# A change to a kernel

A Trainium2 kernel in raw Bass. Each change is traced through the code before it is run; then its result is given, and at the end why.

## The inputs

The reference program's inputs, by name, type and shape:

~~~text
L0_attn_a_hidden_states: float32 [16, 1024, 256]
L0_attn_a_w_qkv: float32 [768, 256]
L0_attn_a_b_qkv: float32 [768]
L0_attn_b_Wq: float32 [256, 256]
L0_attn_b_Wk: float32 [256, 256]
L0_attn_b_Wv: float32 [256, 256]
L0_attn_b_Wo: float32 [256, 256]
L0_attn_b_lambda_q1: float32 [8]
L0_attn_b_lambda_k1: float32 [8]
L0_attn_b_lambda_q2: float32 [8]
L0_attn_b_lambda_k2: float32 [8]
L0_attn_b_subln_g: float32 [16]
L0_ffn_cn_w1: float32 [256, 256]
L0_ffn_cn_b1: float32 [256]
L0_ffn_cn_w2: float32 [256, 128]
L0_ffn_cn_b2: float32 [128]
L0_ffn_cn_w3: float32 [128, 64]
L0_ffn_cn_b3: float32 [64]
L0_ffn_cn_w4: float32 [64, 1]
L0_ffn_cn_b4: float32 [1]
L0_ffn_gc_w1: float32 [256, 128]
L0_ffn_gc_b1: float32 [128]
L0_ffn_gc_w2: float32 [128, 64]
L0_ffn_gc_b2: float32 [64]
L0_ffn_gc_w3: float32 [64, 1]
L0_ffn_gc_b3: float32 [1]
L0_ffn_adaptive_range: float32 [1]
~~~

## The kernel

This version passes the check below. Parts that the changes do not touch are left out, as marked.

~~~python
from contextlib import ExitStack
import concourse.bass as bass
from concourse import mybir
F32 = mybir.dt.float32
BF16 = mybir.dt.bfloat16
ALU = mybir.AluOpType
ACT = mybir.ActivationFunctionType
AX = mybir.AxisListType
P = 128
N, D = 1024, 256
T = N // P
C = D // P
HALF = 512
NB = N // HALF
EPS = 1e-5
LB = 32
LH = 16
LD = D // LH
LC = LH // C
RB = N // LD
DH = 32
DD = 8
DP = DD // 2
VH = DH // 2
VW = 32
G = 4
NG = DH // G
SLOTS = 3
PARTS = 3
Q_ROWS = [(0, 0, 1), (1, 0, 1), (2, 0, 2), (4, 1, 2)]
K_ROWS = [(0, 0, 3), (3, 0, 2), (5, 0, 1)]
PAD = 72
KQ = PAD
KM = PAD + PARTS
LAMBDA_INIT = 0.8 - 0.6 * 2.718281828459045 ** (-0.3 * 12)
def build(nc, a, out, scratch):
    B = a["x"].shape[0]
    with ExitStack() as ctx:
        def sb(name, shape, dt=F32):
            return ctx.enter_context(nc.sbuf_tensor(name, shape, dt))
        sems = []
        def sem(name):
            s = ctx.enter_context(nc.semaphore(name))
            sems.append(s)
            return s
        ps = ctx.enter_context(nc.psum_tensor("ps", [P, 8, HALF], F32))
# ... lines 47 to 78 left out
        ident = sb("ident", [P, P])
# ... lines 80 to 85 left out
        nhalf = sb("nhalf", [P, T * VH])
# ... lines 87 to 90 left out
        nlam = sb("nlam", [P, 1])
        lt = sb("lt", [P, 8])
        big = sb("big", [P, 2 * G * N])
        tail = sb("tail", [P, NG * N])
        qop = sb("qop", [P, SLOTS, G, N], BF16)
        kop = sb("kop", [P, SLOTS, G, N], BF16)
        spare = sb("spare", [P, PARTS * N])
# ... lines 98 to 100 left out
        mbuf = sb("mbuf", [P, 768])
# ... lines 102 to 108 left out
        s_w = sem("s_w")
        s_c = sem("s_c")
# ... lines 111 to 116 left out
        s_x0 = sem("s_x0")
        def tokens(ap, b, t0, t1):
            return ap[bass.ds(b, 1), t0 * P:t1 * P, :].rearrange("b (t p) d -> p (b t) d", p=P)
        with nc.Block() as block:
            @block.sync
            def _(sp):
                sp.dma_start(xin[:, :, :], tokens(a["x"], 0, 0, T)).then_inc(s_x0, 16)
                for dst, src in loads:
                    full = tuple(slice(None) for _ in src.shape)
                    sp.dma_start(dst[full], src).then_inc(s_w, 16)
# ... lines 127 to 129 left out
            def _(pool):
                pool.memset(nhalf[:, :], -0.5)
                pool.memset(qop[:, :, :, :], 0.0).then_inc(s_c, 1)
                pool.memset(kop[:, :, :, :], 1.0).then_inc(s_c, 1)
                pool.wait_ge(s_c, 2)
                pool.memset(kop[0:64, :, :, :], 0.0).then_inc(s_c, 1)
# ... lines 136 to 138 left out
                pool.memset(vp[:, :, :, LD:LD + 1], 1.0).then_inc(s_c, 1)
                pool.wait_ge(s_c, 5)
            s_v0, s_lam = sem("s_v0"), sem("s_lam")
            @block.vector
            def _(v):
# ... lines 144 to 158 left out
                link(v.tensor_scalar(gain[:, :], gain[:, :], 1.0 - LAMBDA_INIT, None, ALU.mult))
                for c in range(C):
                    link(v.tensor_scalar(wo[:, c, :], wo[:, c, :], gain[:, c:c + 1], None, ALU.mult))
                link(v.tensor_tensor(lamv[:, 0, :], lamv[:, 0, :], lamv[:, 1, :], ALU.mult))
                link(v.tensor_tensor(lamv[:, 2, :], lamv[:, 2, :], lamv[:, 3, :], ALU.mult))
                link(v.tensor_reduce(lt[:, 0:1], lamv[:, 0, :], AX.X, ALU.add))
                link(v.tensor_reduce(lt[:, 1:2], lamv[:, 2, :], AX.X, ALU.add))
# ... lines 166 to 169 left out
        s_v1 = sem("s_v1")
        with nc.Block() as block:
            @block.vector
            def _(v):
# ... lines 174 to 176 left out
                v.tensor_scalar(nlam[:, :], lt[:, 4:5], -LAMBDA_INIT, None, ALU.add).then_inc(s_v1, 1)
                v.wait_ge(s_v1, 2)
            @block.gpsimd
            def _(pool):
                pool.wait_ge(s_w, 16 * len(loads))
                pool.memset(kop[64:P, :, :, :], 0.0).then_inc(s_c, 1)
                pool.wait_ge(s_c, 6)
            @block.sync
            def _(sp):
                sp.wait_ge(s_c, 6)
                sp.dma_start(kop[PAD:KM, :, :, :], a["minus"]).then_inc(s_w, 16)
                sp.wait_ge(s_w, 16 * len(loads) + 16)
        def layernorm(tag, x=x):
            s_st, s_mv, s_rs, s_h, s_tp = (sem(f"{tag}_{n}") for n in ("st", "mv", "rs", "h", "tp"))
            with nc.Block() as block:
                @block.vector
                def _(v):
# ... lines 194 to 199 left out
                    v.tensor_scalar(rstd[:, :], mv[:, :, 1], EPS, None, ALU.add).then_inc(s_rs, 1)
                    v.wait_ge(s_rs, 2)
                    for t in range(T):
                        v.tensor_scalar(h[:, t, :], x[:, t, :], mv[:, t, 0:1], rstd[:, t:t + 1],
                                        ALU.subtract, ALU.mult).then_inc(s_h, 1)
                    for n in range(NB):
                        v.wait_ge(s_tp, (T // NB) * (n + 1))
                        v.tensor_copy(hT[:, 1, n * HALF:(n + 1) * HALF], ps[:, NB + n, :])
                @block.gpsimd
                def _(pool):
                    pool.wait_ge(s_rs, 1)
                    pool.tensor_tensor(rstd[:, :], rstd[:, :], nhalf[:, 0:T], ALU.pow).then_inc(s_rs, 1)
                @block.tensor
                def _(pe):
                    for t in range(T):
                        pe.wait_ge(s_h, t + 1)
                        for c in range(C):
                            at = (t % 4) * P
                            mm = pe.transpose(ps[:, c * NB + t // 4, at:at + P], h[:, t, c * P:(c + 1) * P],
                                              ident[:, :])
                        mm.then_inc(s_tp, 1)
                @block.scalar
                def _(act):
                    for n in range(NB):
                        act.wait_ge(s_tp, (T // NB) * (n + 1))
                        act.copy(hT[:, 0, n * HALF:(n + 1) * HALF], ps[:, n, :])
        def local_attention():
            qkT = big[:, 0:4 * N].rearrange("p (m n) -> p m n", m=4)
            vz = big[:, 4 * N:8 * N].rearrange("p (t h w) -> p t h w", t=T, w=2 * LD)
            vze = big[:, 4 * N:8 * N].rearrange("p (t j e s d) -> p t j e s d", t=T, e=2, s=2, d=LD)
            PT = [tail[:, 2 * N * i:2 * N * (i + 1)].rearrange("p (h n) -> p h n", h=LH) for i in range(2)]
            hw = h[:, :, :].rearrange("p t d -> p (t d)")
            kx = [w[:, i * N:(i + 1) * N].rearrange("p (h n) -> p h n", h=LC)
                  for w in (tail[:, 4 * N:6 * N], hw) for i in range(C)]
            o3 = 6 * N
            sd = [tail[:, o3 + i * HALF:o3 + (i + 1) * HALF].rearrange("p (h n) -> p h n", h=LH) for i in range(2)]
            o4 = o3 + 2 * HALF
            pr = [tail[:, o4 + i * HALF:o4 + (i + 1) * HALF].rearrange("p (h n) -> p h n", h=LH) for i in range(2)]
            mx, zs, rz = (mbuf[:, i * T * LH:(i + 1) * T * LH].rearrange("p (t h) -> p t h", t=T) for i in range(3))
            s_qk = sem("la_qk")
            s_qke = sem("la_qke")
            s_val = sem("la_val")
            s_z = sem("la_z")
            with nc.Block() as block:
                @block.tensor
                def _(pe):
                    for m in range(4):
                        for n in range(NB):
                            for c in range(C):
                                mm = pe.matmul(ps[:, m * NB + n, :], w_qkv[:, c, m * P:(m + 1) * P],
                                               hT[:, c, n * HALF:(n + 1) * HALF], start=c == 0, stop=c == C - 1)
                        mm.then_inc(s_qk, 1)
                    for t in range(T):
                        pe.wait_ge(s_qke, t // 4 + 1)
                        for c in range(C):
                            mm = pe.matmul(ps[:, t // 2, (t % 2) * D:(t % 2 + 1) * D], hT[:, c, t * P:(t + 1) * P],
                                           w_qkv[:, c, 2 * D:3 * D], start=c == 0, stop=c == C - 1)
                        mm.then_inc(s_val, 1)
# ... lines 258 to 264 left out
                def _(v):
                    v.wait_ge(s_z, 1)
                    bias = b_v[:, :].rearrange("p (j e d) -> p j e d", e=2, d=LD)
                    for t in range(0, T, 2):
                        v.wait_ge(s_val, t + 2)
                        src = ps[:, t // 2, :].rearrange("p (t j e d) -> p t j e d", t=2, e=2, d=LD)
                        for i in range(2):
                            for e in range(2):
                                v.tensor_tensor(vze[:, t + i, :, e, e, :], src[:, i, :, e, :], bias[:, :, e, :], ALU.add)
                @block.gpsimd
                def _(pool):
                    pool.memset(big[:, 4 * N:8 * N], 0.0).then_inc(s_z, 1)
                    for i in range(2):
                        pool.memset(PT[i], 0.0)
            s_kx, s_sc, s_mx, s_sd = sem("la_kx"), sem("la_sc"), sem("la_mx"), sem("la_sd")
            s_pr, s_zs, s_rz, s_nm = sem("la_pr"), sem("la_zs"), sem("la_rz"), sem("la_nm")
            s_tr, s_pv, s_pa, s_o, s_x = sem("la_tr"), sem("la_pv"), sem("la_pa"), sem("la_o"), sem("la_x")
            s_rg = sem("la_rg")
            BLK = P // LB
            BY_ACT = BLK - 1
            with nc.Block() as block:
                @block.gpsimd
                def _(pool):
                    for t in range(T):
                        for c in range(C):
# ... lines 290 to 292 left out
                            pool.tensor_tensor(kx[i % len(kx)], qkT[:, 2 + c, t * P:(t + 1) * P][:, None, :].to_broadcast([P, LC, P]),
                                               hmask[:, :, None].to_broadcast([P, LC, P]), ALU.mult).then_inc(s_kx, 1)
                @block.tensor
                def _(pe):
                    def scores(t):
                        if t >= 2:
                            pe.wait_ge(s_sd, t - 1)
                        for c in range(C):
                            pe.wait_ge(s_kx, C * t + c + 1)
                            for b in range(BLK):
                                r = slice(b * LB, (b + 1) * LB)
                                mm = pe.matmul(ps[r, t % 2, c * 256:(c + 1) * 256],
# ... lines 305 to 307 left out
                            mm.then_inc(s_sc, 1)
                    def values(t):
# ... lines 310 to 313 left out
                        for c in range(C):
                            for e in range(2):
                                for j in range(4):
                                    i = LC * c + 2 * j + e
                                    mm = pe.matmul(ps[32 * j:32 * (j + 1), 2 + t % 2, c * P:(c + 1) * P],
                                                   vz[:, t, i, :], PT[t % 2][:, i, :], start=e == 0, stop=e == 1,
                                                   skip_group_check=True)
                        mm.then_inc(s_o, 1)
# ... lines 322 to 327 left out
                    pick = ident[:, :].rearrange("p (h e d) -> p e h d", e=2, d=LD)
                    for c in range(C):
                        by = hT[:, c, :].rearrange("p (r i) -> p i r", i=LD)
                        for i in range(LD):
                            for e in range(2):
                                at = (i % 8) * 64
                                mm = pe.matmul(ps[e * RB:(e + 1) * RB, 4 + 2 * c + i // 8, at:at + 64], by[:, i, :],
                                               pick[:, e], start=True, stop=True)
                            if i % 8 == 7:
                                mm.then_inc(s_rg, 1)
                @block.vector
                def _(v):
                    def shift(t):
                        v.wait_ge(s_sc, C * (t + 1))
                        s3 = ps[:, t % 2, :].rearrange("p (h n) -> p h n", h=LH)
                        v.tensor_reduce(mx[:, t, :], s3, AX.X, ALU.max).then_inc(s_mx, 1)
                        v.wait_ge(s_mx, t + 1)
                        v.tensor_tensor(sd[t % 2], s3, mx[:, t, :][:, :, None].to_broadcast([P, LH, LB]),
                                        ALU.subtract).then_inc(s_sd, 1)
                    def turn(t):
                        v.wait_ge(s_pr, t + 1)
                        v.tensor_reduce(zs[:, t, :], pr[t % 2], AX.X, ALU.add).then_inc(s_zs, 1)
                        v.wait_ge(s_zs, t + 1)
                        v.reciprocal(rz[:, t, :], zs[:, t, :]).then_inc(s_rz, 1)
                        v.wait_ge(s_rz, t + 1)
                        v.tensor_tensor(sd[t % 2], pr[t % 2], rz[:, t, :][:, :, None].to_broadcast([P, LH, LB]),
                                        ALU.mult).then_inc(s_nm, 1)
                        v.wait_ge(s_nm, t + 1)
                        v.transpose(pr[t % 2], sd[t % 2]).then_inc(s_tr, 1)
                        v.wait_ge(s_tr, t + 1)
                        if t >= 2:
                            v.wait_ge(s_o, t - 1)
                        r = slice(BY_ACT * LB, P)
                        v.tensor_copy(PT[t % 2][r, :, r], pr[t % 2][r]).then_inc(s_pv, 1)
                    for t in range(T + 1):
                        if t < T:
                            shift(t)
                        if t >= 1:
                            turn(t - 1)
                    for k in range(2 * C):
                        c, i0 = k // 2, (k % 2) * 8
                        v.wait_ge(s_rg, k + 1)
                        xv, xi = (y[:, 4 * c:4 * c + 4, i0 * LD:(i0 + 8) * LD].rearrange("p h (i d) -> p h i d", d=LD)
                                  for y in (x, xin))
                        v.tensor_tensor(xv, xi, ps[:, 4 + k, :].rearrange("p (i h d) -> p h i d", i=8, d=LD), ALU.add)
                @block.scalar
                def _(act):
                    def exponentials(t):
# ... lines 376 to 379 left out
                        act.activation(pr[t % 2], sd[t % 2], ACT.Exp, scale=LD ** -0.5).then_inc(s_pr, 1)
                    def place(t):
# ... lines 382 to 384 left out
                        for b in range(BY_ACT):
                            r = slice(b * LB, (b + 1) * LB)
                            act.copy(PT[t % 2][r, :, r], pr[t % 2][r]).then_inc(s_pa, 1)
                    def keep(t):
                        act.wait_ge(s_o, t + 1)
                        act.copy(hT[:, :, t * P:(t + 1) * P],
                                 ps[:, 2 + t % 2, 0:D].rearrange("p (c n) -> p c n", c=C)).then_inc(s_x, 1)
# ... lines 392 to 398 left out
        def ffn(tag, b=None):
            U = big[:, 0:2 * N].rearrange("p (m n) -> p m n", m=C)
            V = big[:, 2 * N:4 * N].rearrange("p (m n) -> p m n", m=C)
            pre = big[:, 4 * N:6 * N].rearrange("p (m n) -> p m n", m=C)
            tmp = big[:, 6 * N:8 * N].rearrange("p (m n) -> p m n", m=C)
            ah = big[:, 6 * N:8 * N].rearrange("p (t d) -> p t d", t=T)
            a1 = tail[:, 0:2 * N].rearrange("p (m n) -> p m n", m=C)
            a2 = tail[:, 2 * N:3 * N]
            a3 = tail[0:64, 3 * N:4 * N]
            th = [tail[:, 4 * N:5 * N], tail[:, 5 * N:6 * N]]
            sm = tail[:, 7 * N:8 * N]
# ... lines 410 to 418 left out
            s_l1, s_eu, s_ev = sem(f"{tag}_l1"), sem(f"{tag}_eu"), sem(f"{tag}_ev")
            s_gm, s_g, s_ga = sem(f"{tag}_gm"), sem(f"{tag}_g"), sem(f"{tag}_ga")
            s_a1, s_l2, s_a2 = sem(f"{tag}_a1"), sem(f"{tag}_l2"), sem(f"{tag}_a2")
            s_l3, s_a3, s_l4, s_th = sem(f"{tag}_l3"), sem(f"{tag}_a3"), sem(f"{tag}_l4"), sem(f"{tag}_th")
            s_cc, s_vb, s_pre = sem(f"{tag}_cc"), sem(f"{tag}_vb"), sem(f"{tag}_pre")
            s_v, s_bv, s_p, s_ah, s_f = (sem(f"{tag}_{n}") for n in ("v", "bv", "p", "ah", "f"))
            s_xt, s_in, s_out = (sem(f"{tag}_{n}") for n in ("xt", "in", "out"))
            CYCLES = 3
            def half(n):
                return slice(n * HALF, (n + 1) * HALF)
            with nc.Block() as block:
                @block.tensor
                def _(pe):
                    for n in range(NB):
                        for k, w in enumerate((w1, w1t)):
                            for m in range(C):
                                for c in range(C):
                                    mm = pe.matmul(ps[:, 4 * k + m * NB + n, :], w[:, c, m * P:(m + 1) * P],
                                                   hT[:, c, half(n)], start=c == 0, stop=c == C - 1)
                                mm.then_inc(s_l1, 1)
                    for i in range(CYCLES):
                        for n in range(NB):
                            pe.wait_ge(s_a1, C * (NB * i + n + 1))
                            pe.wait_ge(s_eu, C * NB)
                            for c in range(C):
                                mm = pe.matmul(ps[:, n, :], w2[:, c, :], a1[:, c, half(n)], start=c == 0,
                                               stop=c == C - 1)
                            mm.then_inc(s_l2, 1)
                        if i == 0:
                            pe.wait_ge(s_gm, 1)
                            pe.wait_ge(s_ev, C * NB)
                            for c in range(C):
                                mm = pe.matmul(ps[:, 7, 0:1], g1[:, c, :], gm[:, c:c + 1], start=c == 0,
                                               stop=c == C - 1)
                            mm.then_inc(s_g, 1)
# ... lines 454 to 462 left out
                        for n in range(NB):
# ... lines 464 to 469 left out
                            for t in range(4 * n, 4 * n + 4):
                                mm = pe.matmul(ps[:, 6, 8 * i + t:8 * i + t + 1], a3[:, t * P:(t + 1) * P], w4[:, :],
                                               start=True, stop=True)
                            mm.then_inc(s_bv, 1)
                @block.scalar
                def _(act):
                    for n in range(NB):
                        for m in range(C):
# ... lines 478 to 480 left out
                            act.copy(U[:, m, half(n)], ps[:, NB * m + n, :]).then_inc(s_eu, 1)
                    for i in range(CYCLES):
# ... lines 483 to 485 left out
                        if i == 0:
                            act.wait_ge(s_g, 1)
                            act.activation(ga, ps[:, 7, 0:1], ACT.Gelu, bias=c1[:, 0:1], scale=1.0 / N).then_inc(s_ga, 1)
# ... lines 489 to 514 left out
                def _(v):
# ... lines 516 to 520 left out
                    v.tensor_reduce(gm, hT[:, :, :], AX.X, ALU.add).then_inc(s_gm, 1)
# ... lines 522 to 528 left out
                    link(v.tensor_tensor(gk, gt, k7[:, :], ALU.mult))
                    link(v.tensor_scalar(base, gk, 0.1, None, ALU.add))
                    def both(ap):
                        return ap[:, None, :].to_broadcast([P, C, HALF])
                    for n in range(NB):
                        v.wait_ge(s_th, n + 1)
                        link(v.tensor_scalar(th[0][:, half(n)], th[0][:, half(n)], k3[:, 0:1], base, ALU.mult, ALU.add))
                        link(v.tensor_tensor(tmp[:, :, half(n)], V[:, :, half(n)], both(th[0][:, half(n)]), ALU.mult))
                        v.tensor_tensor(pre[:, :, half(n)], U[:, :, half(n)], tmp[:, :, half(n)],
                                        ALU.add).then_inc(s_pre, 1)
                    v.wait_ge(s_pre, NB)
                    for n in range(NB):
                        v.wait_ge(s_th, NB + n + 1)
                        v.tensor_scalar(th[1][:, half(n)], th[1][:, half(n)], k3[:, 0:1], base, ALU.mult,
                                        ALU.add).then_inc(s_cc, 1)
                        v.wait_ge(s_cc, n + 1)
                        link(v.tensor_tensor(tmp[:, 0, half(n)], th[0][:, half(n)], th[1][:, half(n)], ALU.mult))
                        link(v.tensor_scalar(tmp[:, 0, half(n)], tmp[:, 0, half(n)], -1.0, 1.0, ALU.mult, ALU.add))
                        v.wait_ge(s_a1, C * (NB + n + 1))
                        link(v.tensor_tensor(pre[:, :, half(n)], U[:, :, half(n)], both(tmp[:, 0, half(n)]), ALU.mult))
                        v.wait_ge(s_vb, NB * (n + 1))
                        v.tensor_tensor(pre[:, :, half(n)], pre[:, :, half(n)], V[:, :, half(n)],
                                        ALU.add).then_inc(s_pre, 1)
                    v.wait_ge(s_th, NB * (CYCLES - 1) + 1)
                    link(v.tensor_scalar(ck, tz, k3[:, 0:1], base, ALU.mult, ALU.add))
                    ck1, ck2, ck3 = (ck[:, 8 * i:8 * i + 8] for i in range(3))
                    link(v.tensor_tensor(s1, ck1, ck2, ALU.mult))
                    link(v.tensor_scalar(s2, s1, -1.0, 1.0, ALU.mult, ALU.add))
                    link(v.tensor_tensor(s3, ck1, ck2, ALU.add))
                    link(v.tensor_tensor(s4, s3, ck3, ALU.mult))
                    v.tensor_tensor(s5, s2, s4, ALU.subtract).then_inc(s_f, 1)
                    link(v.tensor_tensor(s6, s2, ck3, ALU.mult))
                    link(v.tensor_tensor(s7, s6, s3, ALU.add))
                    link(v.tensor_scalar(s8, s7, -1.0, None, ALU.mult))
                    Q = D // 4
                    for t in range(T):
                        for k, (src, f) in enumerate(((2, s7), (3, s8), (0, s8), (1, s7))):
                            v.scalar_tensor_tensor(out=x[:, t, k * Q:(k + 1) * Q], in0=h[:, t, src * Q:(src + 1) * Q],
                                                   scalar=f[:, t:t + 1], in1=x[:, t, k * Q:(k + 1) * Q],
                                                   op0=ALU.mult, op1=ALU.add).then_inc(s_p, 1)
                @block.gpsimd
                def _(pool):
                    for n in range(NB):
                        pool.wait_ge(s_cc, n + 1)
                        pool.tensor_tensor(tmp[:, 1, half(n)], th[0][:, half(n)], th[1][:, half(n)],
                                           ALU.add).then_inc(s_vb, 1)
                        pool.wait_ge(s_vb, NB * n + 1)
                        pool.tensor_tensor(V[:, :, half(n)], V[:, :, half(n)],
                                           tmp[:, 1, half(n)][:, None, :].to_broadcast([P, C, HALF]),
                                           ALU.mult).then_inc(s_vb, 1)
                    for t in range(T):
                        pool.wait_ge(s_ah, t + 1)
                        pool.wait_ge(s_p, 4 * t + 4)
                        pool.tensor_tensor(x[:, t, :], x[:, t, :], ah[:, t, :], ALU.add).then_inc(s_xt, 1)
                if b is not None:
# ... lines 584 to 591 left out
        def diff_project():
            rt = [big[:, i * N:(i + 1) * N] for i in range(8)]
            s_pj, s_rm = sem("dp_pj"), sem("dp_rm")
            s_ra, s_c1, s_r1, s_c2, s_c3, s_wr = ([sem(f"dp_{n}{c}") for c in range(2)]
                                                 for n in ("ra", "c1", "r1", "c2", "c3", "wr"))
            with nc.Block() as block:
                @block.tensor
                def _(pe):
                    for u, w in enumerate((wq, wk)):
                        for m in range(C):
                            for n in range(NB):
                                for c in range(C):
                                    mm = pe.matmul(ps[:, 4 * u + m * NB + n, :], w[:, c, m * P:(m + 1) * P],
                                                   hT[:, c, n * HALF:(n + 1) * HALF], start=c == 0, stop=c == C - 1)
                            mm.then_inc(s_pj, 1)
                def rotated(eng, u, c):
# ... lines 608 to 610 left out
                    eng.tensor_tensor(rt[4 + c], rt[2 * c], rt[2 * c + 1],
                                      ALU.subtract if c == 0 else ALU.add).then_inc(s_ra[c], 1)
# ... lines 613 to 621 left out
                def _(v):
                    def multiply(u):
# ... lines 624 to 626 left out
                        for i, (m, tab) in enumerate(((0, cosT), (0, sinT), (1, sinT), (1, cosT))):
                            v.wait_ge(s_pj, C * u + m + 1)
                            src = ps[:, 4 * u + NB * m:4 * u + NB * m + NB, :].rearrange("p b n -> p (b n)")
                            v.tensor_tensor(rt[(0, 2, 1, 3)[i]], src, tab[:, :], ALU.mult).then_inc(s_rm, 1)
# ... lines 631 to 644 left out
                @block.scalar
                def _(act):
                    for u in range(2):
                        for c in range(2):
                            act.wait_ge(s_ra[c], u + 1)
                            if u:
                                act.wait_ge(s_wr[c], 16)
                            act.copy(parts[:, c, 0, :], rt[4 + c]).then_inc(s_c1[c], 1)
                        for c in range(2):
                            act.wait_ge(s_r1[c], u + 1)
                            act.copy(parts[:, c, 1, :], rt[6 + c]).then_inc(s_c2[c], 1)
                @block.sync
                def _(sp):
                    for u in range(2):
                        for c in range(2):
                            sp.wait_ge(s_c3[c], u + 1)
                            sp.dma_start(scratch[u, :, c].rearrange("a r n -> r a n"),
# ... lines 662 to 670 stand in the diff
            s_mr = sem("da_mr")
            s_mf = sem("da_mf")
            s_mc = sem("da_mc")
            s_mt, s_mts = sem("da_mt"), sem("da_mts")
            s_sc, s_ex, s_pv, s_oe = sem("da_sc"), sem("da_ex"), sem("da_pv"), sem("da_oe")
            DMAS = len(Q_ROWS) + len(K_ROWS)
            STEPS = G * T
            LAST = NG * STEPS
            AHEAD = STEPS + 8
            TURN = 3
# ... lines 681 to 687 stand in the diff
            def at(e, after):
                m = e + AHEAD - after
                return m // STEPS if m % STEPS == STEPS - 1 and 0 <= m < LAST else None
            def tile_due(e):
                k = e - G - 1
                return k // G if k % G == 0 and 0 <= k < LAST else None
            s_vj = sem("da_vj")
            s_ve = sem("da_ve")
            VB = (0, 1, 6, 7)
            with nc.Block() as block:
                @block.sync
                def _(sp):
                    def operands(g):
                        s = g % SLOTS
                        if g >= SLOTS:
                            sp.wait_ge(s_sc, NB * STEPS * (g - SLOTS + 1))
                        heads = slice(G * g, G * (g + 1))
                        for op, u, rows in ((qop, 0, Q_ROWS), (kop, 1, K_ROWS)):
                            for r, p0, np_ in rows:
                                src = scratch[u].rearrange("a c (i h) n -> (a c i) h n", h=DH)
                                sp.dma_start(op[r * DD:(r + np_) * DD, s, :, :],
                                             src[p0 * DD:(p0 + np_) * DD, heads, :]).then_inc(s_op[s], 16)
                    def maxima(g):
                        s = g % SLOTS
                        sp.wait_ge(s_mts, g + 1)
                        sp.dma_start(qop[PAD:KM, s, :, :].rearrange("s g (t n) -> s (g t) n", n=P),
# ... lines 714 to 717 left out
                    for g in range(1, NG):
                        maxima(g)
                        if g + SLOTS - 1 < NG:
                            operands(g + SLOTS - 1)
                @block.tensor
                def _(pe):
                    def max_scores(m, n):
                        g, hl, t = m // STEPS, m % STEPS // T, m % T
                        s, k = g % SLOTS, NB * m + n
                        if m % STEPS == 0 and n == 0:
                            pe.wait_ge(s_op[s], 16 * DMAS * (g // SLOTS + 1))
                        if k >= len(MB):
                            pe.wait_ge(s_mr, k - len(MB) + 1)
                        if k % (NB * STEPS) == NB * TURN and g >= 1:
                            pe.wait_ge(s_mts, g)
                        pe.matmul(ps[:, MB[k % len(MB)], :], qop[0:KQ, s, hl, t * P:(t + 1) * P],
                                  kop[0:KQ, s, hl, n * HALF:(n + 1) * HALF],
                                  start=True, stop=True).then_inc(s_ms, 1)
                    def turn_maxima(g):
                        pe.wait_ge(s_mc, CUTS * (g + 1))
                        k, turned = turn_at(g)
                        pe.wait_ge(s_mr, min(k - len(MB) + 1, NB * LAST))
                        pe.transpose(turned, mpart[:, :, :].rearrange("p s k -> p (s k)"),
                                     identb[:, :]).then_inc(s_mt, 1)
                    def exp_scores(e, n):
                        g, t, hl = e // STEPS, e % STEPS // G, e % G
# ... lines 744 to 752 stand in the diff
                        g, t = kt // T, kt % T
                        if part == 0:
                            pe.wait_ge(s_ex, NB * G * (kt + 1))
                            if t == 0 and g >= 1:
                                pe.wait_ge(s_oe, g)
                        for i in range(G):
                            n = (i + part) % NB
                            mm = pe.matmul(ps[VW * i:VW * (i + 1), OB + n, :], vp[:, t, (G * g + i) // 2, :],
                                           prob[:, kt % 2, i, n * HALF:(n + 1) * HALF],
                                           start=t == 0, stop=t == T - 1)
                        mm.then_inc(s_pv, 1)
                    def project_v(t):
                        for c in range(C):
                            mm = pe.matmul(ps[:, VB[t // 2], (t % 2) * D:(t % 2 + 1) * D], hT[:, c, t * P:(t + 1) * P],
                                           wv[:, c, :], start=c == 0, stop=c == C - 1)
                        mm.then_inc(s_vj, 1)
                    for e in CLOCK:
                        if 0 <= e + AHEAD - 1 < T:
                            project_v(e + AHEAD - 1)
                        if e == 0:
                            pe.wait_ge(s_ve, T // 2)
                        for n in range(NB):
                            if 0 <= e < LAST:
                                exp_scores(e, n)
                            if e + AHEAD < LAST:
                                max_scores(e + AHEAD, n)
                        if at(e, TURN) is not None:
                            turn_maxima(at(e, TURN))
# ... lines 781 to 786 stand in the diff
                        g, i = m // STEPS, m % STEPS
                        for n in range(NB):
                            v.wait_ge(s_ms, NB * m + n + 1)
                            v.tensor_reduce(mxb[:, g % 2, i, n:n + 1], ps[:, MB[(NB * m + n) % len(MB)], :], AX.X,
                                            ALU.max).then_inc(s_mr, 1)
                    for m in range(LAST):
                        reduce(m)
                        if m % STEPS == STEPS - 1:
# ... lines 795 to 800 stand in the diff
                        s, done = g % 2, [CUTS * g]
                        def link(ins):
                            done[0] += 1
                            ins.then_inc(s_mc, 1)
                            pool.wait_ge(s_mc, done[0])
                        pool.wait_ge(s_mf, g + 1)
                        if g >= 1:
                            pool.wait_ge(s_mt, g)
                        link(pool.tensor_copy(mpart[:, 0, :], mfull[:, s, :]))
                        link(pool.tensor_tensor(mrem[:, 0, :], mfull[:, s, :], mpart[:, 0, :], ALU.subtract))
                        link(pool.tensor_copy(mpart[:, 1, :], mrem[:, 0, :]))
                        link(pool.tensor_tensor(mrem[:, 1, :], mrem[:, 0, :], mpart[:, 1, :], ALU.subtract))
# ... lines 813 to 818 stand in the diff
                        kt, hl = e // G, e % G
                        if kt >= 2 and hl == 0:
                            act.wait_ge(s_pv, NB * (kt - 1))
# ... lines 822 to 828 stand in the diff
                        if g >= 1:
                            act.wait_ge(s_md[(g - 1) % SLOTS], 16 * ((g - 1) // SLOTS + 1))
                        act.copy(mT[:, :], turn_at(g)[1]).then_inc(s_mts, 1)
                    def keep_output(g):
                        act.wait_ge(s_pv, NB * T * (g + 1))
                        act.copy(oT[:, g, :], ps[:, OB:OB + NB, :].rearrange("p b n -> p (b n)")).then_inc(s_oe, 1)
                    for t in range(0, T, 2):
                        act.wait_ge(s_vj, t + 2)
                        act.copy(vp[:, t:t + 2, :, 0:LD],
                                 ps[:, VB[t // 2], :].rearrange("p (t h d) -> p t h d", t=2, h=VH)).then_inc(s_ve, 1)
                    for e in CLOCK:
                        if 0 <= e < LAST:
                            exponentials(e)
                        if at(e, TURN) is not None:
                            keep_maxima(at(e, TURN))
# ... lines 844 to 947 stand in the diff
            layernorm("n2")
            ffn("f1")
            layernorm("n3")
            diff_project()
            diff_attention()
            diff_output()
            layernorm("n4")
            ffn("f2", b)
            for s in sems[nonloop:]:
                nc.vector.sem_clear(s)
            nc.all_engine_barrier()
def rope_tables():
    import numpy as np
    freq = np.array([1.0, 10.0, 100.0, float.fromhex("0x1.f400020000000p+9")], np.float32)
    ang = (np.arange(N, dtype=np.float32)[None, :] * freq[:, None]).astype(np.float64)
    rows = np.repeat(np.arange(DP), DH)
    return np.cos(ang)[rows].astype(np.float32), np.sin(ang)[rows].astype(np.float32)
def kernel(**inputs):
# ... lines 966 to 976 left out
    def pairs(w):
        return np.ascontiguousarray(w.reshape(D, DH, DP, 2).transpose(0, 3, 2, 1)).reshape(D, D)
# ... lines 979 to 981 left out
    q = D // 4
    sign = np.ones((D, 1), np.float32)
    sign[0:q] = -1
    sign[3 * q:] = -1
    arrays = {
        "x": z[A + "hidden_states"],
        "w_qkv": chunks(z[A + "w_qkv"].T),
        "b_qk": column(z[A + "b_qkv"][:2 * D]),
        "b_v": every(z[A + "b_qkv"][2 * D:]),
# ... lines 991 to 998 left out
        "rng": every(z[F + "adaptive_range"]), "gain": column(np.tile(z[Bb + "subln_g"], VH)),
# ... lines 1000 to 1002 left out
        "ident": np.eye(P, dtype=np.float32),
        "hmask": np.kron(np.eye(LC, dtype=np.float32), np.ones((LD, 1), np.float32)),
        "sign": column(np.ascontiguousarray(sign[:, 0])),
        "minus": -np.ones((PARTS, SLOTS, G, N), ml_dtypes.bfloat16),
# ... lines 1007 to 1015 left out
    scratch = nc.dram_tensor("scratch", (2, PARTS, 2, P, N), BF16, kind="Internal").ap()
# ... lines 1017 to 1019 left out
~~~

## The check

Each version is built for the chip and then run in the instruction-level simulator with its race detector on. The run must end, and the outputs must be finite and agree with the reference within bounds. A version can fail by a data race, a semaphore race, a deadlock, NaN or inf, wrong values, a read of memory that it has not written, or a refusal by the build. The simulator fills memory that was never written with NaN and refuses most reads of bytes that still belong to an earlier tile. The race detector takes semaphore waits and drains, with what follows from them, as order. Queue order serves between TensorE's matmuls and transposes, except in the row-tile case below; on another engine it does not order a compute instruction's write after an earlier compute instruction's read, whatever the distance. It also counts as data races, when nothing orders them, two engines on one PSUM bank and 32-partition quadrant, reads included; two matmuls from different row tiles of one tiling mode into one bank and quadrant; and two Pool instructions in which different Q7 cores both read or both write the same 16 partitions, the cores being counted from each operand's start partition. A wait on an engine's compute instruction covers its earlier compute instructions. Most reads of SBUF or PSUM bytes last written under another tensor's name are refused, padding included.

## Change 1, to the kernel above

~~~diff
--- before.py
+++ after.py
@@ -662,9 +662,64 @@
                                          parts[:, c, :, :]).then_inc(s_wr[c], 16)
                     for c in range(2):
                         sp.wait_ge(s_wr[c], 32)
+        nonloop = len(sems)
+        s_tp, s_rz, s_nm, s_at, s_sq = (sem(f"do_{n}") for n in ("tp", "rz", "nm", "at", "sq"))
+        s_ss, s_sv, s_pw, s_an = (sem(f"do_{n}") for n in ("ss", "sv", "pw", "an"))
+        oT = tail[:, :].rearrange("p (g n) -> p g n", g=NG)
+        attended = spare[:, 0:T * D].rearrange("p (t d) -> p t d", t=T)
+        HV = VH // 2
+        o5 = T * D
+        nrm = [spare[:, o5 + i * 2 * P:o5 + (i + 1) * 2 * P].rearrange("p (k d) -> p k d", d=LD) for i in range(2)]
+        o5 += 4 * P
+        diff = [spare[:, o5 + i * P:o5 + (i + 1) * P].rearrange("p (v d) -> p v d", d=LD) for i in range(2)]
+        o5 += 2 * P
+        sq = [spare[:, o5 + i * P:o5 + (i + 1) * P].rearrange("p (v d) -> p v d", d=LD) for i in range(2)]
+        rz = mbuf[:, 0:2 * T * DH // 2].rearrange("p (j k) -> p j k", j=2 * T)
+        ss, sv, rr = (mbuf[:, i:i + 2 * T * HV].rearrange("p (j v) -> p j v", j=2 * T) for i in (256, 384, 512))
+        def output_bank(j):
+            return 4 + j % 2 if j < T else j % 2
+        def turn_output(pe, j):
+            g0, t = NG // 2 * (j // T), j % T
+            if j % T >= 2:
+                pe.wait_ge(s_nm, j - 1)
+            for g in range(g0, g0 + NG // 2):
+                mm = pe.transpose(ps[:, output_bank(j), (g - g0) * P:(g - g0 + 1) * P],
+                                  oT[:, g, t * P:(t + 1) * P], ident[:, :])
+            mm.then_inc(s_tp, 1)
+        def combine(v, j):
+            v.wait_ge(s_tp, j + 1)
+            src = ps[:, output_bank(j), :].rearrange("p (k w) -> p k w", w=VW)
+            v.reciprocal(rz[:, j, :], src[:, :, LD]).then_inc(s_rz, 1)
+            v.wait_ge(s_rz, j + 1)
+            v.tensor_tensor(nrm[j % 2], src[:, :, 0:LD], rz[:, j, :][:, :, None].to_broadcast([P, DH // 2, LD]),
+                            ALU.mult).then_inc(s_nm, 1)
+            v.wait_ge(s_nm, j + 1)
+            if j >= 2:
+                v.wait_ge(s_sq, j - 1)
+                v.wait_ge(s_an, j - 1)
+            pair = nrm[j % 2].rearrange("p (v c) d -> p v c d", c=2)
+            v.scalar_tensor_tensor(out=diff[j % 2], in0=pair[:, :, 1, :], scalar=nlam[:, 0:1],
+                                   in1=pair[:, :, 0, :], op0=ALU.mult, op1=ALU.add).then_inc(s_at, 1)
+        def square(pool, j):
+            pool.wait_ge(s_at, j + 1)
+            if j >= 2:
+                pool.wait_ge(s_ss, j - 1)
+            pool.tensor_tensor(sq[j % 2], diff[j % 2], diff[j % 2], ALU.mult).then_inc(s_sq, 1)
+        def mean_square(v, j):
+            v.wait_ge(s_sq, j + 1)
+            v.tensor_reduce(ss[:, j, :], sq[j % 2], AX.X, ALU.add).then_inc(s_ss, 1)
+            v.wait_ge(s_ss, j + 1)
+            v.tensor_scalar(sv[:, j, :], ss[:, j, :], 1.0 / LD, EPS, ALU.mult, ALU.add).then_inc(s_sv, 1)
+        def inverse_root(pool, j):
+            pool.wait_ge(s_sv, j + 1)
+            pool.tensor_tensor(rr[:, j, :], sv[:, j, :], nhalf[:, 0:HV], ALU.pow).then_inc(s_pw, 1)
+        def normalise(v, j):
+            t, c = j % T, j // T
+            v.wait_ge(s_pw, j + 1)
+            v.tensor_tensor(attended[:, t, c * P:(c + 1) * P].rearrange("p (v d) -> p v d", d=LD), diff[j % 2],
+                            rr[:, j, :][:, :, None].to_broadcast([P, HV, LD]), ALU.mult).then_inc(s_an, 1)
         def diff_attention():
             prob = big[:, :].rearrange("p (s g n) -> p s g n", s=2, g=G)
-            oT = tail[:, :].rearrange("p (g n) -> p g n", g=NG)
             s_op = [sem(f"da_op{i}") for i in range(SLOTS)]
             s_md = [sem(f"da_md{i}") for i in range(SLOTS)]
             s_ms = sem("da_ms")
@@ -681,7 +736,19 @@
             CLOCK = range(-AHEAD, LAST + G + 4)
             CUTS = 5
             EB, MB, OB = (0, 1, 2), (3, 4, 5), 6
+            EXP_BANKS = (0, 1, 2, 3)
+            ALONE = LAST - AHEAD + 4
             scale = DD ** -0.5
+            def exp_bank(k):
+                if k < NB * ALONE:
+                    return EB[k % len(EB)], k - len(EB)
+                bank = EXP_BANKS[k % len(EXP_BANKS)]
+                if k - len(EXP_BANKS) >= NB * ALONE:
+                    return bank, k - len(EXP_BANKS)
+                return bank, max((j for j in range(k) if j < NB * ALONE and EB[j % len(EB)] == bank), default=-1)
+            def output_step(e, after):
+                j = e - after - ALONE
+                return j // 4 if j % 4 == 0 and 0 <= j < 4 * T else None
             def turn_at(g):
                 k = NB * (STEPS * (g + 1) + TURN)
                 return k, ps[0:PARTS * G * T, MB[k % len(MB)], 0:P // 2].bitcast(BF16)
@@ -744,9 +811,12 @@
                         s, k = g % SLOTS, NB * e + n
                         if e % STEPS == 0 and n == 0:
                             pe.wait_ge(s_md[s], 16 * (g // SLOTS + 1))
-                        if k >= len(EB):
-                            pe.wait_ge(s_ex, k - len(EB) + 1)
-                        pe.matmul(ps[:, EB[k % len(EB)], :], kop[0:KM, s, hl, t * P:(t + 1) * P],
+                        bank, last = exp_bank(k)
+                        if last >= 0:
+                            pe.wait_ge(s_ex, last + 1)
+                        if k == NB * ALONE:
+                            pe.wait_ge(s_mr, NB * LAST)
+                        pe.matmul(ps[:, bank, :], kop[0:KM, s, hl, t * P:(t + 1) * P],
                                   qop[0:KM, s, hl, n * HALF:(n + 1) * HALF],
                                   start=True, stop=True).then_inc(s_sc, 1)
                     def values(kt, part):
@@ -781,6 +851,10 @@
                         for part in range(NB):
                             if tile_due(e - 2 * part) is not None:
                                 values(tile_due(e - 2 * part), part)
+                        if output_step(e, 0) is not None:
+                            if output_step(e, 0) == 0:
+                                pe.wait_ge(s_mts, NG)
+                            turn_output(pe, output_step(e, 0))
                 @block.vector
                 def _(v):
                     def reduce(m):
@@ -795,6 +869,13 @@
                             g = m // STEPS
                             v.wait_ge(s_mr, NB * STEPS * (g + 1))
                             v.tensor_reduce(mfull[:, g % 2, :], mxb[:, g % 2, :, :], AX.X, ALU.max).then_inc(s_mf, 1)
+                    for j in range(T + 2):
+                        if j < T:
+                            combine(v, j)
+                        if 1 <= j <= T:
+                            mean_square(v, j - 1)
+                        if j >= 2:
+                            normalise(v, j - 2)
                 @block.gpsimd
                 def _(pool):
                     def cut(g):
@@ -813,6 +894,11 @@
                         link(pool.tensor_copy(mpart[:, 2, :], mrem[:, 1, :]))
                     for g in range(NG):
                         cut(g)
+                    for j in range(T + 1):
+                        if j < T:
+                            square(pool, j)
+                        if j >= 1:
+                            inverse_root(pool, j - 1)
                 @block.scalar
                 def _(act):
                     def exponentials(e):
@@ -822,7 +908,7 @@
                         for n in range(NB):
                             k = NB * e + n
                             act.wait_ge(s_sc, k + 1)
-                            act.activation(prob[:, kt % 2, hl, n * HALF:(n + 1) * HALF], ps[:, EB[k % len(EB)], :],
+                            act.activation(prob[:, kt % 2, hl, n * HALF:(n + 1) * HALF], ps[:, exp_bank(k)[0], :],
                                            ACT.Exp, scale=scale).then_inc(s_ex, 1)
                     def keep_maxima(g):
                         act.wait_ge(s_mt, g + 1)
@@ -844,104 +930,60 @@
                         if tile_due(e - 3) is not None and tile_due(e - 3) % T == T - 1:
                             keep_output(tile_due(e - 3) // T)
         def diff_output():
-            oT = tail[:, :].rearrange("p (g n) -> p g n", g=NG)
-            nrm = big[:, 0:DH * LD].rearrange("p (k d) -> p k d", d=LD)
-            at = big[:, 1 * N:3 * N].rearrange("p (t v d) -> p t v d", t=T, v=VH)
-            atf = big[:, 1 * N:3 * N].rearrange("p (t d) -> p t d", t=T)
-            sq = big[:, 3 * N:5 * N].rearrange("p (t v d) -> p t v d", t=T, v=VH)
-            an = big[:, 5 * N:7 * N].rearrange("p (t v d) -> p t v d", t=T, v=VH)
-            anf = big[:, 5 * N:7 * N].rearrange("p (t d) -> p t d", t=T)
-            rz = mbuf[:, 0:T * DH].rearrange("p (t k) -> p t k", t=T)
-            ss = mbuf[:, 256:384].rearrange("p (t v) -> p t v", t=T)
-            sv = mbuf[:, 384:512].rearrange("p (t v) -> p t v", t=T)
-            rr = mbuf[:, 512:640].rearrange("p (t v) -> p t v", t=T)
             aT = hT
-            s_tp, s_rz, s_nm, s_at, s_sq = (sem(f"do_{n}") for n in ("tp", "rz", "nm", "at", "sq"))
-            s_ss, s_sv, s_pw, s_an = (sem(f"do_{n}") for n in ("ss", "sv", "pw", "an"))
             s_wt, s_we, s_wm, s_wx = (sem(f"do_{n}") for n in ("wt", "we", "wm", "wx"))
             with nc.Block() as block:
                 @block.tensor
                 def _(pe):
-                    def turn(t):
-                        if t >= 2:
-                            pe.wait_ge(s_nm, t - 1)
-                        for g in range(NG):
-                            mm = pe.transpose(ps[:, 2 * (t % 2) + g // 4, (g % 4) * P:(g % 4 + 1) * P],
-                                              oT[:, g, t * P:(t + 1) * P], ident[:, :])
-                        mm.then_inc(s_tp, 1)
-                    def features(t):
-                        pe.wait_ge(s_an, t + 1)
-                        if t >= 2:
-                            pe.wait_ge(s_we, t - 1)
-                        for c in range(C):
-                            mm = pe.transpose(ps[:, 4 + t % 2, c * P:(c + 1) * P], anf[:, t, c * P:(c + 1) * P],
-                                              ident[:, :])
-                        mm.then_inc(s_wt, 1)
+                    def features(t, c):
+                        pe.wait_ge(s_an, c * T + t + 1)
+                        if t >= 4 and c == 0:
+                            pe.wait_ge(s_we, t - 3)
+                        pe.transpose(ps[:, 4 + t % 4, c * P:(c + 1) * P], attended[:, t, c * P:(c + 1) * P],
+                                     ident[:, :]).then_inc(s_wt, 1)
                     def project(t):
                         pe.wait_ge(s_we, t + 1)
                         if t >= 2:
                             pe.wait_ge(s_wx, t - 1)
                         for c in range(C):
-                            mm = pe.matmul(ps[:, 6 + t % 2, 0:D], aT[:, c, t * P:(t + 1) * P],
+                            mm = pe.matmul(ps[:, 2 + t % 2, 0:D], aT[:, c, t * P:(t + 1) * P],
                                            wo[:, c, :], start=c == 0, stop=c == C - 1)
                         mm.then_inc(s_wm, 1)
                     for t in range(T + 3):
                         if t < T:
-                            turn(t)
+                            turn_output(pe, T + t)
+                            features(t, 0)
                         if 2 <= t < T + 2:
-                            features(t - 2)
+                            features(t - 2, 1)
                         if t >= 3:
                             project(t - 3)
                 @block.vector
                 def _(v):
-                    def combine(t):
-                        v.wait_ge(s_tp, t + 1)
-                        src = ps[:, 2 * (t % 2):2 * (t % 2) + 2, :].rearrange("p b (k w) -> p (b k) w", w=VW)
-                        v.reciprocal(rz[:, t, :], src[:, :, LD]).then_inc(s_rz, 1)
-                        v.wait_ge(s_rz, t + 1)
-                        v.tensor_tensor(nrm, src[:, :, 0:LD], rz[:, t, :][:, :, None].to_broadcast([P, DH, LD]),
-                                        ALU.mult).then_inc(s_nm, 1)
-                        v.wait_ge(s_nm, t + 1)
-                        pair = nrm.rearrange("p (v c) d -> p v c d", c=2)
-                        v.scalar_tensor_tensor(out=at[:, t], in0=pair[:, :, 1, :], scalar=nlam[:, 0:1],
-                                               in1=pair[:, :, 0, :], op0=ALU.mult, op1=ALU.add).then_inc(s_at, 1)
-                    def mean_square(t):
-                        v.wait_ge(s_sq, t + 1)
-                        v.tensor_reduce(ss[:, t, :], sq[:, t], AX.X, ALU.add).then_inc(s_ss, 1)
-                        v.wait_ge(s_ss, t + 1)
-                        v.tensor_scalar(sv[:, t, :], ss[:, t, :], 1.0 / LD, EPS, ALU.mult, ALU.add).then_inc(s_sv, 1)
-                    def normalise(t):
-                        v.wait_ge(s_pw, t + 1)
-                        v.tensor_tensor(an[:, t], at[:, t], rr[:, t, :][:, :, None].to_broadcast([P, VH, LD]),
-                                        ALU.mult).then_inc(s_an, 1)
                     def residual(t):
                         v.wait_ge(s_wm, t + 1)
-                        v.tensor_tensor(x[:, t, :], x[:, t, :], ps[:, 6 + t % 2, 0:D], ALU.add).then_inc(s_wx, 1)
+                        v.tensor_tensor(x[:, t, :], x[:, t, :], ps[:, 2 + t % 2, 0:D], ALU.add).then_inc(s_wx, 1)
                     for t in range(T + 4):
                         if t < T:
-                            combine(t)
+                            combine(v, T + t)
                         if 1 <= t <= T:
-                            mean_square(t - 1)
+                            mean_square(v, T + t - 1)
                         if 2 <= t < T + 2:
-                            normalise(t - 2)
+                            normalise(v, T + t - 2)
                         if t >= 4:
                             residual(t - 4)
                 @block.gpsimd
                 def _(pool):
-                    for t in range(T):
-                        pool.wait_ge(s_sv, t + 1)
-                        pool.tensor_tensor(rr[:, t, :], sv[:, t, :], nhalf[:, 0:VH], ALU.pow).then_inc(s_pw, 1)
+                    for t in range(T + 1):
+                        if t < T:
+                            square(pool, T + t)
+                        if t >= 1:
+                            inverse_root(pool, T + t - 1)
                 @block.scalar
                 def _(act):
-                    for t in range(T + 2):
-                        if t < T:
-                            act.wait_ge(s_at, t + 1)
-                            act.activation(sq[:, t], at[:, t], ACT.Square).then_inc(s_sq, 1)
-                        if t >= 2:
-                            act.wait_ge(s_wt, t - 1)
-                            act.copy(aT[:, :, (t - 2) * P:(t - 1) * P],
-                                     ps[:, 4 + t % 2, 0:D].rearrange("p (c n) -> p c n", c=C)).then_inc(s_we, 1)
-        nonloop = len(sems)
+                    for t in range(T):
+                        act.wait_ge(s_wt, min(t + 3, T) + t + 1)
+                        act.copy(aT[:, :, t * P:(t + 1) * P],
+                                 ps[:, 4 + t % 4, 0:D].rearrange("p (c n) -> p c n", c=C)).then_inc(s_we, 1)
         with nc.Fori(0, B) as b:
             layernorm("n1", xin)
             local_attention()
~~~

### Trace

1. The hunks in order.
 - Build scope: the `do_` semaphores, `oT` (view of `tail`), `attended`, `nrm`, `diff`, `sq` (views of `spare`), `rz`, `ss`, `sv`, `rr` (views of `mbuf`), and helpers `turn_output`, `combine`, `square`, `mean_square`, `inverse_root`, `normalise`. `nonloop = len(sems)` moves ahead of them.
 - `diff_attention`: `EXP_BANKS`, `ALONE`, `exp_bank`, `output_step`.
 - PE: `exp_scores` takes its bank and wait from `exp_bank` and adds a wait on `s_mr`. `turn_output` is added to the clock loop, with a wait on `s_mts`.
 - Vector: a loop over `range(T + 2)` with `combine`, `mean_square`, `normalise`.
 - Pool: a loop with `square`, `inverse_root`.
 - Scalar: the activation reads bank `exp_bank(k)[0]`.
 - `diff_output`: second half (j = 8..15) on banks 0,1; features on banks 4..7; projection on banks 2,3; squares move from Scalar to Pool.

2. Sizes. T = 8, D = 256, P = 128, so `attended` takes 2048 words, `nrm` 2*256 = 512, `diff` 2*128 = 256, `sq` 256. The sum is 3072 = `PARTS * N`, which fits exactly. `rz` takes 16*16 = 256 words and `ss`, `sv`, `rr` take 128 each, ending at 384, 512 and 640 of 768. Whether the maxima buffers also live in `mbuf` or `spare` is in lines left out.

3. Semaphore clearing. The `do_` semaphores are now created after `nonloop`, so `for s in sems[nonloop:]` still clears them on each pass of the batch loop. They start at 0 on the first pass. This closes.

4. Does the bank switch of the exponentials collide? ALONE = 256 - 40 + 4 = 220, so the switch is at k = 440.
 - k = 440: bank 0, last j below 440 with j % 3 == 0 is 438, so the wait is `s_ex >= 439`.
 - k = 441: bank 1, last is 439, wait 440. k = 442: bank 2, last is 437, wait 438.
 - k = 443: bank 3, default -1. Bank 3 was a maxima bank, but `pe.wait_ge(s_mr, NB * LAST)` at k = 440 waits for all 512 reductions. The last `max_scores` call is at e = 215.
 - k = 444: last is 440, and from there the distance is four.
 Scalar reads the same `exp_bank(k)[0]` after `s_sc >= k + 1`. Closed.

5. Can PE pass these waits? At e = 220 it needs the exponentials of e = 219. Scalar reaches them once `s_pv` is at 2*53 = 106, and tile 52's second part is issued at e = 4*52 + 5 + 2 = 215. The `s_mr` count of 512 comes from the Vector `reduce` loop, which precedes the new Vector loop. No cycle here.

6. First output transposes, e = 220, j = 0, bank 4. The last maxima turn is at e + 40 - 3 = 255, so e = 218. Its k is 518, and 518 % 3 = 2 selects bank 5. `pe.wait_ge(s_mts, NG)` asks for 8, which Scalar's `keep_maxima(7)` gives at e = 218. `keep_output(3)` is at e = 4*31 + 8 = 132, earlier on Scalar, so the wait covers the writes of `oT[:, 0:4]`. Bank 4 was last read by the reduction of k = 511, covered by step 4. Four fp32 transposes of 128 columns fill one bank. Closed. Later, `s_nm >= j - 1` protects each of the two banks.

7. Vector rewriting `nrm[j % 2]`: has its reader at j - 2 finished? Iteration j - 1 ran `mean_square(v, j - 2)`, which waits `s_sq >= j - 1`. `square(pool, j - 2)` itself waited `s_at >= j - 1`. The `scalar_tensor_tensor` of j - 2 is therefore complete. This closes.

8. Vector rewriting `diff[j % 2]` has readers `square(j - 2)` on Pool and `normalise(j - 2)` on Vector. The guards in `combine` are:
 `if j >= 2: v.wait_ge(s_sq, j - 1); v.wait_ge(s_an, j - 1)`.
 They cover the memory. Can they be met? `s_an` is incremented only by `normalise`: `ALU.mult).then_inc(s_an, 1)`, issued on Vector. The Vector loop by hand:
 - j = 0: `combine(v, 0)`: waits `s_tp` 1, `s_rz` 1, `s_nm` 1; increments `s_at` to 1.
 - j = 1: `combine(v, 1)`, `s_at` to 2; `mean_square(v, 0)`: waits `s_sq` 1, given by Pool `square(0)`; `s_sv` to 1. `if j >= 2` is false, so there is no `normalise`.
 - j = 2: `combine(v, 2)` comes first in the body. It waits `s_tp` 3, performs the reciprocal and multiply to `s_nm` 3, waits `s_sq >= 1` (met), then waits `s_an >= 1`. `normalise(v, 0)`, the first increment of `s_an`, is the third call of this same iteration, behind the wait.
 Vector's own later instruction is the only source. The Trainium skill's overview gives each engine its own instruction stream and program counter, so a wait in Vector's stream cannot be passed to reach `normalise(v, 0)`. `s_an` stays at 0 and Vector waits for ever.

9. Does anything else feed `s_an`? Pool's new loop increments `s_sq` and `s_pw` only. PE in `diff_output` only waits on `s_an`, and that block comes afterwards. The clear at the end of the batch pass is not reached. There is no escape.

10. What the stall holds up: Pool does `square(0)`, `square(1)`, `inverse_root(0)`, then `square(2)` waits `s_at >= 3`, which never comes. PE passes j = 2 on `s_nm >= 1`, j = 3 on 2 and j = 4 on 3, then at j = 5 (e = 240) waits `s_nm >= 4`. Scalar then starves as well.

11. Remaining places. Pool `square` rewrites `sq[j % 2]` after `s_ss >= j - 1`, which is correct. Its two inputs and its output start at partition 0, so the cores keep to the same partitions. In `diff_output`, `features(t, c)` has distinct banks 4..7 with `s_we >= t - 3`, and projection uses 2,3 with `s_wx`. Scalar's count `min(t + 3, T) + t + 1`: at t = 0, the `s_wt` order is (0,0), (1,0), (2,0), (0,1), so 4 is right; at t = 7, 8 + 8 = 16 is right. That block's Vector loop repeats the order of step 8: `combine(v, T + t)` at t = 2 wants `s_an >= 9`, but `normalise(v, 8)` follows it, so it would stall too.

12. Weighing. No data race or illegal operand appears in the printed lines before Vector's j = 2, and the bank moves are covered by waits. The self-wait on `s_an` is certain on every schedule, in the first batch pass. The forecast is a hang in the attention block, with Vector stopped on `s_an >= 1`.

Verdict before the run: it deadlocks (chance of passing: 2 in 100).

### Result

The version deadlocked.

~~~text
DeadlockException: Deadlock detected!
simulate(): machine quiescent with 52 timeline(s) still parked — deadlock:
  core 0 I-4274: parked on SemWait { wait: SyncWait { sync_type: semaphore, id: 108, ant_name: Some("do_nm"), wait_mode: sem_ge_imm, wait_value: Some(4), wait_reg: None }, receive_overhead_ns: 29 }
  core 0 I-5458: parked on SemWait { wait: SyncWait { sync_type: semaphore, id: 114, ant_name: Some("do_an"), wait_mode: sem_ge_imm, wait_value: Some(1), wait_reg: None }, receive_overhead_ns: 7 }
~~~

## Trying a fix

Step 8 found this fault: I-5458 is Vector's `do_an` wait for 1 in `combine(v, 2)`, ahead of `normalise(v, 0)`. I-4274, `do_nm` for 4, is PE's held j = 5 of step 10. Step 11 names the same order in `diff_output`; both loops need `normalise` before `combine`.

~~~diff
--- before.py
+++ after.py
@@ -871,10 +871,10 @@
                             v.tensor_reduce(mfull[:, g % 2, :], mxb[:, g % 2, :, :], AX.X, ALU.max).then_inc(s_mf, 1)
                     for j in range(T + 2):
+                        if j >= 2:
+                            normalise(v, j - 2)
                         if j < T:
                             combine(v, j)
                         if 1 <= j <= T:
                             mean_square(v, j - 1)
-                        if j >= 2:
-                            normalise(v, j - 2)
                 @block.gpsimd
                 def _(pool):
@@ -964,10 +964,10 @@
                         v.tensor_tensor(x[:, t, :], x[:, t, :], ps[:, 2 + t % 2, 0:D], ALU.add).then_inc(s_wx, 1)
                     for t in range(T + 4):
+                        if 2 <= t < T + 2:
+                            normalise(v, T + t - 2)
                         if t < T:
                             combine(v, T + t)
                         if 1 <= t <= T:
                             mean_square(v, T + t - 1)
-                        if 2 <= t < T + 2:
-                            normalise(v, T + t - 2)
                         if t >= 4:
                             residual(t - 4)
~~~

At j = 2, `normalise(v, 0)` needs `s_pw` 1. Pool gives it after `square(1)`, whose `s_at` 2 came at j = 1, and after `mean_square(v, 0)`. Then `s_an` reaches 1 and `combine(v, 2)` passes; the second loop repeats this with counts 8 higher. Both guards on `diff` stay. The remaining risk is a second fault hidden by the hang, likely in left-out views of `spare` or `mbuf`; the printed waits and banks hold. Chance of passing: 86 in 100.

The patched version passed the check.

The pass confirms the forecast: with `normalise` first in both Vector loops, the `s_an` wait is met, and no second fault showed; the patched version was not run on a chip. Both `diff` guards stay, so this is a cure. It gives up an overlap: the reciprocal and multiply of `combine` now queue behind `normalise`, which waits for Pool's `s_pw`. By the code, issuing `normalise(v, j - 2)` inside `combine`, after the multiply and before the `s_an` wait, would also do, if the last two `normalise` calls of each loop are kept after its last `combine`; this was not run. What is needed is thus `normalise` before that wait, not before all of `combine`. No run tested either hunk alone.

## Why change 1 failed

The rule comes from the code: a queue cannot pass a wait whose only increment it issues later. Before the change, `at[:, t]` gave each tile its own place, so `combine` could stand ahead of `normalise` with no reuse wait. Two slots of `diff` brought that wait in, and the order stayed.

A chip would hang too: the overview page of the Trainium skill gives each engine one instruction stream and program counter, and its hang guide lists unsatisfiable semaphore waits as a cause.

The trace in hindsight. The verdict before the run was right, and step 8 decided it by running Vector's loop by hand. Step 10's PE wait matches the other printed wait. The doubt whether anything else feeds `s_an` (step 9) is settled by the parked wait. Step 11's second stall was never reached by the failing run, and the patched version reorders that loop as well, so no run shows it alone. Step 2 left the other users of `mbuf` and `spare` to lines left out; the patched version keeps those placements and passed.

To carry over. When a software-pipelined loop on one engine adds a buffer-reuse wait, find where that engine itself issues the awaited increment and check that it precedes the wait in program order; with two slots, a reader that trails by two iterations has to be issued before the write that reuses its slot.
